# A change to a kernel

A Trainium2 kernel in Tile for eight cores. Each change is traced through the code before it is run; then its result is given, and at the end why.

## The inputs

From the reference program:

~~~python
kernel_name = 'mk_early_fusion_d1_tok_img2048_r4_c209aa'
~~~

The reference program's inputs, by name, type and shape, before any split over the cores:

~~~text
x: bfloat16 [8, 192, 64, 2]
txt: bfloat16 [8, 128, 512]
L0_tok_log_dt: bfloat16 [192]
L0_tok_B_ri: bfloat16 [192, 64, 2]
L0_tok_inv_A_real: bfloat16 [192, 64]
L0_tok_A_imag: bfloat16 [192, 64]
L0_attn_Wq: bfloat16 [512, 512]
L0_attn_Wk: bfloat16 [512, 128]
L0_attn_Wv: bfloat16 [512, 128]
L0_attn_Wo: bfloat16 [512, 512]
L0_ffn_w1: bfloat16 [2048, 512]
L0_ffn_b1: bfloat16 [2048]
L0_ffn_w2: bfloat16 [512, 2048]
L0_ffn_b2: bfloat16 [512]
~~~

## The kernel

This version passes the check below. Parts that the changes do not touch are left out, as marked.

~~~python
import numpy as np
from concourse import mybir, bass
from concourse.masks import make_identity
from concourse.replica_groups import get_cc_xor_peer_info
F32 = mybir.dt.float32
I32 = mybir.dt.int32
BF = mybir.dt.bfloat16
OP = mybir.AluOpType
AF = mybir.ActivationFunctionType
AX = mybir.AxisListType
ALL = [list(range(8))]
CORES = ("core_a", "core_b", "hbm")
MAGIC = 12582912.0
LIMIT = 79
TWO_PI = float(2 * np.pi)
TAGS = {"txn": "a2a_s", "kabs": "sin_", "slowl": "gin1", "slow": "wqn", "ptC0": "u0", "ptA0": "u2", "ptB1": "u1", "ptC1": "u4", "gj0": "wqn", "gj1": "wqn", "gj2": "wqn", "gr0": "xsq", "ktm": "dwt", "xin": "rcx",  "gr1": "rope",
        "tokscr": "wall", "vt": "gin1", "q6": "g1", "gin0": "wqx", "gin2": "gin1", "gin1": "wqx", "gq0": "u2", "gq1": "ptC2", "gq2": "u0", "s1n": "h2b", "s2n": "res", "cpt": "attn"}
def input_shard_spec():
    return {
        "x": (None, CORES, None, None),
        "txt": (CORES, None, None),
        "L0_tok_log_dt": (CORES,),
        "L0_tok_B_ri": (CORES, None, None),
        "L0_tok_inv_A_real": (CORES, None),
        "L0_tok_A_imag": (CORES, None),
        "L0_ffn_w1": (CORES, None),
        "L0_ffn_w2": (None, CORES),
    }
def rope_tables():
    d = np.arange(16)
    theta = (1.0 / 10000.0 ** (2.0 * (np.arange(8, dtype=np.float32)) / 16)).astype(np.float32)
    m = np.arange(320, dtype=np.float32)[None, :] * theta[d // 2][:, None]
    c, s = np.cos(m), np.sin(m)
    even = (d % 2 == 0)[:, None]
    spm = np.where(even, -s, s)
    s2 = np.where(even, s, -s)
    tq = np.tile(np.concatenate([c, s2]), (4, 1))
    k1 = np.tile(np.concatenate([c, c]), (4, 1))
    k2 = np.tile(np.concatenate([spm, s2]), (4, 1))
    return np.ascontiguousarray(np.stack([tq, k1, k2], 1).astype(np.float32))
def slow_tables():
    t = np.zeros((128, 258), np.float32)
    for g in range(4):
        for d in range(16):
            t[32 * g + d, 32 * g + d] = 1
            t[32 * g + 16 + (d ^ 1), 32 * g + d] = 1
            t[32 * g + d, 128] = 1
        t[32 * g + 16, 129] = 1
    t[:, 130:258] = np.triu(np.full((128, 128), -1e30, np.float32), 1)
    return t
def kernel(tc, ins, outs):
    nc = tc.nc
    eng = mybir.EngineType
    lv = np.concatenate([np.arange(8), np.arange(8) * 8, np.arange(8) * 64, np.arange(8) * 64 + 1]).astype(np.float32)
    lv = np.broadcast_to(lv, (128, 32))
    l_d = nc.inline_tensor(np.ascontiguousarray(lv))
    slow_d = nc.inline_tensor(slow_tables())
    rope_d = nc.inline_tensor(rope_tables())
    with tc.sbuf_pool(name="sb", bufs=1) as sb, \
            tc.psum_pool(name="sc", bufs=2) as psc, \
            tc.psum_pool(name="mm", bufs=2) as pmm, \
            tc.psum_pool(name="pv", bufs=1) as ppv, \
            tc.manual_schedule(engines={eng.PE, eng.DVE, eng.Activation, eng.Pool, eng.SP}):
        body(tc, nc, ins, outs[0], sb, psc, pmm, ppv, l_d, rope_d, slow_d)
def body(tc, nc, ins, out, sb, psc, pmm, ppv, l_d, rope_d, slow_d):
    V, S, P, T, D = nc.vector, nc.scalar, nc.gpsimd, nc.tensor, nc.sync
    def tile(shape, dt, name):
        return sb.tile(shape, dt, name=name, tag=TAGS.get(name, name))
    def mmt(shape, dt, name="mm"):
        return pmm.tile(shape, dt, name=name, tag="mm")
    def mul(e, o, a, b):
        e.tensor_tensor(o, a, b, OP.mult)
# ... lines 73 to 80 left out
    won = tile([128, 4, 512], BF, "won")
    txt = tile([128, 512], BF, "txt")
    rope = tile([128, 3, 320], F32, "rope")
    w1n = tile([128, 2, 512], BF, "w1n")
    w2n = tile([128, 4, 256], BF, "w2n")
# ... lines 86 to 88 left out
    S.dma_start(out=sin_[:, 2, :], in_=ins["L0_tok_A_imag"].rearrange("(a b) n -> a (b n)", b=2))
    D.dma_start(out=ldt[:], in_=ins["L0_tok_log_dt"].rearrange("(a b) -> a b", b=2))
    S.dma_start(out=bri[:], in_=ins["L0_tok_B_ri"].rearrange("(a b) n r -> a (b n r)", b=2))
    D.dma_start(out=lrow[:], in_=l_d[:, :])
    S.dma_start(out=xin[:], in_=ins["x"].rearrange("c (a b) n r -> (c a) (b n r)", b=2))
    D.dma_start(out=txt[:], in_=ins["txt"][0])
    D.dma_start(out=wkn[:], in_=ins["L0_attn_Wk"].rearrange("(k p) n -> p k n", p=128))
    D.dma_start(out=wqn[:], in_=ins["L0_attn_Wq"].rearrange("(k p) n -> p k n", p=128))
    D.dma_start(out=w1n[:], in_=ins["L0_ffn_w1"].rearrange("(k p) n -> p k n", p=128))
    D.dma_start(out=w2n[:], in_=ins["L0_ffn_w2"].rearrange("(k p) n -> p k n", p=128))
    D.dma_start(out=wvn[:], in_=ins["L0_attn_Wv"].rearrange("(k p) n -> p k n", p=128))
    D.dma_start(out=rope[:], in_=rope_d[:, :, :])
    D.dma_start(out=won[:], in_=ins["L0_attn_Wo"].rearrange("(k p) n -> p k n", p=128))
    D.dma_start(out=b1r[:], in_=ins["L0_ffn_b1"].rearrange("(o n) -> o n", o=1).to_broadcast([128, 2048]))
    D.dma_start(out=b2r[:], in_=ins["L0_ffn_b2"].rearrange("(o n) -> o n", o=1).to_broadcast([128, 512]))
    csq = tile([128, 1024], BF, "csq")
    csk = tile([128, 640], BF, "csk")
    mrow = tile([128, 320], BF, "mrow")
    V.memset(csq[:].bitcast(F32), 0.0)
    V.memset(csk[:].bitcast(F32), 0.0)
    V.memset(mrow[:].bitcast(F32), 0.0)
    ident = tile([128, 128], BF, "ident")
    make_identity(nc, ident[:])
    ones = tile([128, 128], BF, "ones")
    P.memset(ones[:], 1.0)
    onef = tile([128, 128], F32, "onef")
    P.memset(onef[:], 1.0)
    halfpi = tile([128, 1], F32, "halfpi")
    P.memset(halfpi[:], float(np.pi / 2))
# ... lines 118 to 120 left out
    P.memset(magic[:], MAGIC)
    dmy = tile([128, 2], F32, "dmy")
    P.memset(dmy[:], 0.0)
    gath = tile([128, 7, 3, 512], BF, "gath")
    P.memset(gath[:].rearrange("p a b c -> p (a b c)").bitcast(F32), 0.0)
    S.activation(dmy[:, 1:2], dmy[:, 0:1], AF.Exp)
    identf = tile([128, 128], F32, "identf")
    V.tensor_copy(identf[:], ident[:])
    def warm(n):
        w = ppv.tile([128, 2, 512], F32, name="warm", tag="pv")
        for _ in range(n):
            T.matmul(w[:, 0, :].rearrange("p (a b) -> p a b", a=4), ident[:], ones[:, None, :].to_broadcast([128, 4, 128]),
                     start=True, stop=True)
    V.tensor_copy(sin_[:, 0, :].rearrange("p (b n) -> p b n", b=2), ldt[:].unsqueeze(2).to_broadcast([12, 2, 64]))
    V.tensor_copy(sin_[:, 3:5, :], bri[:].rearrange("p (n r) -> p r n", r=2))
    prm_ps = mmt([128, 5, 12], BF, "prm")
    for i in range(5):
        T.transpose(prm_ps[:, i, :], sin_[:, i, :], ident[0:12, 0:12])
    prm = tile([128, 5, 12], F32, "prm_s")
    V.tensor_copy(prm[:], prm_ps[:])
    cx_ps = mmt([128, 2, 96], BF, "cx")
    xin_v = xin[:].rearrange("p (n r) -> p r n", r=2)
    for i in range(2):
        T.transpose(cx_ps[:, i, :], xin_v[:, i, :], ident[0:96, 0:96])
    ex = tile([128, 2, 12], F32, "ex")
    S.activation(ex[:], prm[:, 0:2, :], AF.Exp)
# ... lines 147 to 156 left out
    mul(P, s_[1], ai, ai)
    P.tensor_tensor(s_[0], s_[0], s_[1], OP.add)
    P.tensor_scalar(s_[0], s_[0], 0.5, None, OP.mult)
    mul(P, s_[3], br, ea)
# ... lines 161 to 163 left out
    mul(P, s_[6], bi, ea)
    P.tensor_tensor(s_[5], s_[5], s_[6], OP.add)
    tsc = tile([128, 8, 32, 12], F32, "tokscr")
    tt, tr, tf, ta, tg, tmag, tsn, tcs = [tsc[:, i] for i in range(8)]
# ... lines 168 to 182 left out
    S.activation(tsn, tf, AF.Sin, scale=TWO_PI)
    S.activation(tcs, ta, AF.Sin, scale=-TWO_PI, bias=halfpi[:])
# ... lines 185 to 225 left out
    for hh in range(2):
# ... lines 227 to 242 left out
    for p12 in range(2):
# ... lines 244 to 247 left out
    xT = tile([128, 4, 320], BF, "xT")
# ... lines 249 to 253 left out
    wk2 = wkx[:].rearrange("p k a g u d -> p k (a g u d)")
    wq2 = wqx[:].rearrange("p k j i g u d -> p k j (i g u d)")
    csv = csk[:, 512:640]
    def wprep(src, dst):
        pt = mmt([128, 4, 128], BF, "pt")
        for k in range(4):
            T.transpose(pt[:, k, :], src(k), ident[:])
        S.copy(dst, pt[:])
    def wprep1():
        for hf in range(2):
            wprep(lambda k: s1n[:, hf, k * 128:(k + 1) * 128],
                  ws[:, 0:1024].rearrange("p (k o) -> p k o", k=4)[:, :, hf * 128:(hf + 1) * 128])
    def wprep2():
        for o in range(2):
            wprep(lambda k: s2n[:, k, o * 128:(o + 1) * 128],
                  ws[:, 1024 + o * 512:1024 + (o + 1) * 512].rearrange("p (k o) -> p k o", k=4))
    def colsum():
        cps = psc.tile([128, 2, 512], F32, name="cps", tag="sc")
        for k in range(4):
            T.matmul(cps[0:1, 0, :], ones[:, 0:1], wk2[:, k, :], start=(k == 0), stop=(k == 3))
            T.matmul(cps[0:1, 1, 0:128], ones[:, 0:1], wvn[:, k, :], start=(k == 0), stop=(k == 3))
        S.mul(csk[0:1, :], cps[0:1].rearrange("p a b -> p (a b)")[:, 0:640], -1.0 / 512)
# ... lines 276 to 280 left out
    ktm = tile([128, 2, 320], BF, "ktm")
    ktn = tile([128, 2, 320], BF, "ktn")
    va = tile([128, 2, 8, 17], BF, "va")
    vb = tile([128, 8, 2, 17], BF, "vb")
# ... lines 285 to 289 left out
    def kproj(s0, n):
        s = slice(s0, s0 + n)
        pk = psc.tile([128, 2, 2, 256], F32, name="pk", tag="sc")
        for p12 in range(2):
            for j in range(2):
                for k in range(4):
                    T.matmul(pk[:, p12, j, 0:n], wk2[:, k, p12 * 256 + j * 128:p12 * 256 + j * 128 + 128], xT[:, k, s],
                             start=(k == 0 and j == 0), stop=False, skip_group_check=True)
        return pk
    def qproj(s0, n, j):
        s = slice(s0, s0 + n)
        pq = psc.tile([128, 4, 256], F32, name="pq", tag="sc")
        for i in range(4):
            for k in range(4):
                T.matmul(pq[:, i, 0:n], wq2[:, k, j, i * 128:i * 128 + 128], xT[:, k, s],
                         start=(k == 0 and i % 2 == 0), stop=(k == 3), skip_group_check=True)
        return pq
    def vproj(k0, kn, hf, pr):
        ks = slice(k0, k0 + kn)
        for k in range(4):
            T.matmul(pr[hf:hf + kn, 0:128], xT[:, k, ks], wvn[:, k, :], start=(k == 0), stop=False, skip_group_check=True)
        if k0 < 192:
            T.matmul(pr[hf:hf + kn, 0:128], mrow[:, ks], csv, start=False, stop=True, skip_group_check=True)
    ts_ = slice(192, 320)
    rbs = tile([128, 320], F32, "rbs")
    S.activation(s1n[:], w1n[:], AF.Sign)
    S.activation(s2n[:], w2n[:], AF.Sign)
    cpq = mmt([128, 512], F32, "cpq")
    for k in range(4):
        T.matmul(cpq[0:1, :], ones[:, 0:1], wqn[:, k, :], start=(k == 0), stop=(k == 3))
    tx_ps = mmt([128, 4, 128], BF, "txp")
    for k in range(4):
        T.transpose(tx_ps[:, k, :], txn[:, k * 128:(k + 1) * 128], ident[:])
    for j in range(2):
        for u in range(2):
            S.mul(csq[0:1, j * 512:(j + 1) * 512].rearrange("p (i g u d) -> p i g u d", i=4, g=4, u=2)[:, :, :, u, :],
                  cpq[0:1, 256 * j:256 * j + 256].rearrange("p (g i d) -> p i g d", g=4, i=4), -1.0 / 512)
    S.copy(xT[:, :, ts_], tx_ps[:])
    P.memset(rk4[:, 2:3], 0.25)
    P.memset(rbs[:, ts_], 1.0)
    wprep1()
    wprep2()
    for k in range(4):
        for j in range(2):
            S.copy(wqx[:, k, j, :, :, 0, :], wqn[:, k, 256 * j:256 * j + 256].rearrange("p (g i d) -> p i g d", g=4, i=4))
    P.tensor_copy(wqf[:, 0:64, 1, :], wqf[:, 0:64, 0, :])
    P.tensor_copy(wqf[:, 64:128, 1, :], wqf[:, 64:128, 0, :])
    pk_t = kproj(192, 128)
    kt_ps = ppv.tile([128, 2, 512], F32, name="kt_ps", tag="pv")
    def ktok(hh):
        for hp in range(6 * hh, 6 * hh + 6):
            for st in range(2):
                vv, qq = ((vre, q6[:, 0]), (vim, q6[:, 2]))[st]
                for be in range(2):
                    for par in range(2):
                        rows = slice(64 * par, 64 * par + 64)
                        qv = qq[rows].rearrange("p (a t) c h -> p a t c h", t=2)[:, :, be, :, hp]
                        T.matmul(kt_ps[64 * be:64 * be + 64, par, hp * 32:hp * 32 + 32].rearrange("p (a c) -> p a c", a=4),
                                 vv[rows, :, hp], qv, start=(st == 0), stop=(st == 1), skip_group_check=True)
        for par in range(2):
            src = kt_ps[:, par, hh * 192:hh * 192 + 192].rearrange("p (h a c) -> p c a h", a=4, c=8)
            dst = a2a_s[:, :, :, 6 * hh:6 * hh + 6, par]
            (V.tensor_copy if par else S.copy)(dst, src)
    ktok(0)
    ktok(1)
    with tc.collective(replica_groups=ALL, shared_outs=[a2a_d[:]], sems=1) as cc:
        (recv,) = cc.sems
        inc = cc.remote_dma_broadcast_einops(a2a_d[:].rearrange("p r a h -> p r (a h)"),
                                             a2a_s[:].rearrange("p s a h t -> p s (a h t)"),
                                             remote_sem=recv, rearrange="R p S f -> S p R f")
# ... lines 360 to 363 left out
    pqt = [qproj(192, 128, 0)]
    V.tensor_tensor(ktm[:, :, ts_], pk_t[:, 0, :, 0:128], rope[:, 1, None, ts_].to_broadcast([128, 2, 128]), OP.mult)
    V.tensor_tensor(ktn[:, :, ts_], pk_t[:, 1, :, 0:128], rope[:, 2, None, ts_].to_broadcast([128, 2, 128]), OP.mult)
    V.tensor_tensor(qT[:, 0, :, ts_], pqt[0][:, :, 0:128], rope[:, 0, None, ts_].to_broadcast([128, 4, 128]), OP.mult)
    colsum()
    pqt.append(qproj(192, 128, 1))
    pr_t = mmt([128, 128], F32, "pr")
    vproj(192, 128, 0, pr_t)
    S.copy(va[:, 1, :, 0:16], pr_t[:].rearrange("p (g d) -> p g d", d=16))
    wall = tile([128, 8, 2064], BF, "wall")
    V.tensor_tensor(kT[:, :, ts_], ktm[:, :, ts_], ktn[:, :, ts_], OP.add)
    V.memset(ws[:, 2048:2064], 0.0)
    V.tensor_copy(ws[:, 2048:2050], wsm[:])
    V.tensor_tensor(ws[:, 2050:2052], wsm[:], ws[:, 2048:2050], OP.subtract)
    with tc.collective(replica_groups=ALL, shared_outs=[wall[:]], sems=1) as cc:
        (recv,) = cc.sems
        inc = cc.remote_dma_broadcast_einops(wall[:], ws[:], remote_sem=recv, repeat="R p f -> S p R f")
        cc.wait_inc(recv, inc, acquire=[wall[:]])
    qtiles = {"A": (0, 128), "B": (128, 64), "C": (192, 128)}
    causal = {"A": [0], "B": [0, 1], "C": [0, 1, 2]}
    ptiles = {}
    def scores(qt, kt, j):
        q0, qn = qtiles[qt]
        if (qt, kt) not in ptiles:
            if kt == 1:
                ptiles[(qt, kt)] = tile([128, 2, 4, 2, qn], BF, f"pt{qt}1")
            else:
                ptiles[(qt, kt)] = tile([128, 2, 4, 4, qn], BF, f"pt{qt}{kt}")
        pt = ptiles[(qt, kt)]
        n = (2 if kt == 1 else 4) * qn
        sps = [psc.tile([128, 2, 512], F32, name="s", tag="sc") for _ in range(2)]
        for g in range(4):
            rows = slice(32 * g, 32 * g + 32)
            ob = sps[g // 2][:, g % 2, 0:n]
            fl = dict(start=True, stop=True, skip_group_check=True)
            if kt == 1:
                for hf in range(2):
                    o = ob[64 * hf:64 * hf + 64].rearrange("p (i q) -> p i q", i=2)
                    T.matmul(o, kT[rows, j, 128:192], qT[rows, j, 2 * hf:2 * hf + 2, q0:q0 + qn], tile_position=(32 * g, 64 * hf), **fl)
            else:
                k0 = 0 if kt == 0 else 192
                o = ob.rearrange("p (i q) -> p i q", i=4)
                T.matmul(o, kT[rows, j, k0:k0 + 128], qT[rows, j, :, q0:q0 + qn], tile_position=(32 * g, 0), **fl)
        for h in range(2):
            dst = pt[:, j, 2 * h:2 * h + 2]
            S.activation(dst.rearrange("p g i q -> p g (i q)"), sps[h][:, :, 0:n], AF.Exp, scale=rk4[:, kt:kt + 1])
            mask(qt, kt, j, h)
    def mask(qt, kt, j, h):
        qn = qtiles[qt][1]
        pt = ptiles[(qt, kt)]
        if (qt, kt) in (("A", 0), ("C", 2)):
            v = pt[:, j, 2 * h:2 * h + 2].rearrange("p g i q -> p (g i) q")
            P.affine_select(v, v, [[0, 8], [1, qn]], OP.is_ge, 0.0, base=0, channel_multiplier=-1)
        if (qt, kt) == ("B", 1):
            for hf in range(2):
                v = pt[64 * hf:64 * hf + 64, j, 2 * h:2 * h + 2].rearrange("p g i q -> p (g i) q")
                P.affine_select(v, v, [[0, 4], [1, qn]], OP.is_ge, 0.0, base=0, channel_multiplier=-1)
    attn = tile([128, 3, 512], BF, "attn")
    rc = tile([128, 3, 2, 16], F32, "rc")
    pvt = {}
    def pv(qt, qi, j):
        q0, qn = qtiles[qt]
        if j == 0:
            pvt[qt] = ppv.tile([128, 2, 512], F32, name="po", tag="pv")
        po = pvt[qt]
        ks = sorted(causal[qt], key=lambda k: (k == {"A": 0, "B": 1, "C": 9}[qt]))
        first = True
        for kt in ks:
            pt = ptiles[(qt, kt)]
            last = kt == ks[-1]
            for g in range(4):
                for i2 in range(2):
                    c0 = (g * 4 + i2 * 2) * 17
                    end = last and g == 3 and i2 == 1
                    if kt == 1:
                        T.matmul(po[0:qn, j, c0:c0 + 34], pt[:, j, g, i2, :], vb[:, 4 * j + g].rearrange("p a e -> p (a e)"),
                                 start=first, stop=end, skip_group_check=True)
                        first = False
                    else:
                        for hf in range(2):
                            T.matmul(po[0:qn, j, c0 + 17 * hf:c0 + 17 * hf + 17], pt[:, j, g, 2 * hf + i2, :],
                                     va[:, 0 if kt == 0 else 1, 4 * j + g, :], start=first, stop=end and hf == 1, skip_group_check=True)
                            first = False
        pov = po[0:qn, j, 0:272].rearrange("p (h e) -> p h e", e=17)
        V.reciprocal(rc[0:qn, qi, j], pov[:, :, 16])
        for hf in range(2):
            o = attn[0:qn, qi, j * 256:(j + 1) * 256].rearrange("p (g f i d) -> p f g i d", g=4, f=2, i=2)[:, hf]
            pin = pov.rearrange("p (g i f) e -> p f g i e", i=2, f=2)[:, hf, :, :, 0:16]
            rin = rc[0:qn, qi, j].rearrange("p (g i f) -> p f g i", i=2, f=2)[:, hf].unsqueeze(3).to_broadcast([qn, 4, 2, 16])
            V.tensor_tensor(o, pin, rin, OP.mult)
    sl = tile([128, 258], F32, "slow")
    mb = tile([128, 128], BF, "slowm")
    mx = tile([128, 3, 2, 4, 4], F32, "slowx")
    ml = tile([128, 3, 2, 4, 128], BF, "slowl")
    def slow():
        S.dma_start(out=sl[:], in_=slow_d[:, :])
        P.memset(ml[:].rearrange("p a b c d -> p (a b c d)").bitcast(F32), 0.0)
        P.memset(mx[:].rearrange("p a b c d -> p (a b c d)"), 0.0)
        V.tensor_copy(mb[:], sl[:, 0:128])
        V.tensor_tensor(kT[:], kT[:], rbs[:, None, :].to_broadcast([128, 2, 320]), OP.mult)
        P.memset(rk4[:], 0.25)
        for qi, (qt, kend, hb) in enumerate((("A", 128, 4), ("B", 192, 2), ("C", 320, 1))):
            q0, qn = qtiles[qt]
            for j in range(2):
                for h0 in range(0, 16, 2 * hb):
                    ps = psc.tile([128, 2, 512], F32, name="s", tag="sc")
                    pv_ = ps[0:qn, :, 0:hb * kend].rearrange("p b (h k) -> p b h k", k=kend)
                    for h in range(h0, h0 + 2 * hb):
                        g, i = divmod(h, 4)
                        rows = slice(32 * g, 32 * g + 32)
                        T.matmul(pv_[:, (h - h0) // hb, h % hb, :], qT[rows, j, i, q0:q0 + qn], kT[rows, j, 0:kend],
                                 start=(h % hb == 0), stop=(h % hb == hb - 1), tile_position=(32 * g, 0), skip_group_check=True)
                    for b in range(2):
                        dg_ = pv_[:, b, :, kend - qn:kend]
                        V.tensor_tensor(dg_, dg_, sl[0:qn, None, 130:130 + qn].to_broadcast([qn, hb, qn]), OP.add)
                    V.tensor_reduce(mx[0:qn, qi, j].rearrange("p g i -> p (g i)")[:, h0:h0 + 2 * hb].rearrange("p (b h) -> p b h", b=2),
                                    pv_, AX.X, OP.max)
                V.tensor_scalar(ml[:, qi, j].rearrange("p i (g r) -> p g i r", g=4)[:, :, :, 16], mx[:, qi, j], -1.0, None, OP.mult)
    def slow2():
        V.tensor_scalar(kT[:], kT[:], sl[:, 128:129], sl[:, 129:130], OP.mult, OP.add)
        for j in range(2):
            for i2 in range(2):
                ps = psc.tile([128, 2, 512], F32, name="s", tag="sc")
                for b in range(2):
                    i = 2 * i2 + b
                    T.matmul(ps[:, b, 0:320], mb[:], qT[:, j, i, :], start=True, stop=False, skip_group_check=True)
                    for qi, (q0, qn) in enumerate(qtiles.values()):
                        T.matmul(ps[:, b, q0:q0 + qn], ml[0:qn, qi, j, i, :], ident[0:qn, 0:qn], start=False, stop=True, skip_group_check=True)
                V.tensor_copy(qT[:, j, 2 * i2:2 * i2 + 2, :], ps[:, :, 0:320])
        for j in range(2):
            scores("C", 2, j)
            scores("A", 0, j)
            scores("C", 0, j)
            scores("C", 1, j)
    tk = slice(0, 192)
    V.tensor_copy(xT[:, :, tk].rearrange("p a (r h) -> p a r h", h=24), a2a_d[:].rearrange("p r a h -> p a r h"))
    V.tensor_tensor(xsq[:, :, tk], xT[:, :, tk], xT[:, :, tk], OP.mult)
    V.tensor_tensor(qT[:, 1, :, ts_], pqt[1][:, :, 0:128], rope[:, 0, None, ts_].to_broadcast([128, 4, 128]), OP.mult)
    fm = tile([128, 4], F32, "fm")
    kabs = tile([128, 2, 320], BF, "kabs")
    st0 = mmt([128, 512], F32, "st")
    for k in range(4):
        T.matmul(st0[0:1, 0:192], ones[:, 0:1], xT[:, k, tk], start=(k == 0), stop=False, skip_group_check=True)
    for t, src in enumerate((xT, xsq)):
        for ci, (k0, kn, hf) in enumerate([(0, 128, 0), (128, 64, 0), (128, 64, 64)]):
            ks = slice(k0, k0 + kn)
            cc0 = 256 + 2 * min(ci, 1)
            for k in range(4):
                T.matmul(st0[hf:hf + kn, cc0 + t:cc0 + t + 1], src[:, k, ks], ones[:, 0:1], start=False, stop=True, skip_group_check=True)
    S.copy(mrow[0:1, tk], st0[0:1, 0:192])
    c4 = tile([128, 2, 2], F32, "c4")
    c5 = tile([128, 2], F32, "c5")
    V.tensor_scalar(c4[:], st0[:, 256:260].rearrange("p (a b) -> p a b", b=2), 1.0 / 512, None, OP.mult)
    V.tensor_tensor(c5[:], c4[:, :, 0], c4[:, :, 0], OP.mult)
    V.scalar_tensor_tensor(c5[:], c4[:, :, 1], 1e-5, c5[:], OP.add, OP.subtract)
    P.tensor_tensor(rcol[:, 0:2], c5[:], mhalf[:], OP.pow)
    V.tensor_scalar(dgf[:, 0, :], identf[:], rcol[:, 0:1], None, OP.mult)
    V.tensor_scalar(dgf[0:64, 1, 0:64], identf[0:64, 0:64], rcol[0:64, 1:2], None, OP.mult)
    P.tensor_scalar(rk4[:, 0:2], rcol[:, 0:2], 0.25, None, OP.mult)
    pk0 = ppv.tile([128, 2, 2, 256], F32, name="pk0", tag="pv")
    for p12 in range(2):
        for j in range(2):
            for k in range(4):
                T.matmul(pk0[:, p12, j, 0:192], wk2[:, k, p12 * 256 + j * 128:p12 * 256 + j * 128 + 128], xT[:, k, tk],
                         start=(k == 0 and j == 0), stop=False, skip_group_check=True)
            T.matmul(pk0[:, p12, j, 0:192], csk[:, p12 * 256 + j * 128:p12 * 256 + j * 128 + 128], mrow[:, tk],
                     start=False, stop=(j == 1), skip_group_check=True)
    shk = [128, 2, 192]
    rb0 = mmt([128, 192], F32, "rb")
    T.matmul(rb0[:, 0:128], onef[:], dgf[:, 0, :], start=True, stop=False, skip_group_check=True)
    T.matmul(rb0[:, 128:192], onef[0:64, :], dgf[0:64, 1, 0:64], start=False, stop=True, skip_group_check=True)
    scores("C", 2, 0)
    V.tensor_copy(rbs[:, tk], rb0[:])
    mul(V, tq[:, tk], rope[:, 0, tk], rbs[:, tk])
    V.tensor_tensor(ktm[:, :, tk], pk0[:, 0, :, 0:192], rope[:, 1, None, tk].to_broadcast(shk), OP.mult)
    V.tensor_tensor(ktn[:, :, tk], pk0[:, 1, :, 0:192], rope[:, 2, None, tk].to_broadcast(shk), OP.mult)
    V.tensor_tensor(kT[:, :, tk], ktm[:, :, tk], ktn[:, :, tk], OP.add)
    mul(P, kabs[:], kT[:], rbs[:, None, :].to_broadcast([128, 2, 320]))
    def qpiece(j, i2):
        pq = mmt([128, 2, 256], F32, "pq")
        for i in range(2):
            c0 = (2 * i2 + i) * 128
            for k in range(4):
                T.matmul(pq[:, i, 0:192], wq2[:, k, j, c0:c0 + 128], xT[:, k, tk], start=(k == 0 and i == 0), stop=False, skip_group_check=True)
            T.matmul(pq[:, i, 0:192], csq[:, j * 512 + c0:j * 512 + c0 + 128], mrow[:, tk], start=False, stop=(i == 1), skip_group_check=True)
        V.tensor_tensor(qT[:, j, 2 * i2:2 * i2 + 2, tk], pq[:, :, 0:192], tq[:, None, tk].to_broadcast(shk), OP.mult)
    qpiece(0, 0)
    qpiece(0, 1)
    scores("C", 2, 1)
    qpiece(1, 0)
    qpiece(1, 1)
    prv = ppv.tile([128, 2, 512], F32, name="prv", tag="pv")
    pr0, pr1 = prv[:, 0], prv[:, 1]
    vproj(0, 128, 0, pr0)
    vproj(128, 64, 0, pr1)
    vproj(128, 64, 64, pr1)
    scores("A", 0, 0)
    scores("A", 0, 1)
    V.tensor_reduce(fm[:, 2:3], kabs[:].rearrange("p a b -> p (a b)"), AX.X, OP.max, apply_absolute_value=True)
    V.tensor_reduce(fm[:, 3:4], qT[:, 1].rearrange("p i q -> p (i q)"), AX.X, OP.max, apply_absolute_value=True)
    V.tensor_reduce(fm[:, 0:1], qT[:, 0].rearrange("p i q -> p (i q)"), AX.X, OP.max, apply_absolute_value=True)
    V.tensor_tensor(fm[:, 1:2], fm[:, 0:1], fm[:, 3:4], OP.max)
    fl_ps = mmt([128, 256], F32, "flp")
    scores("C", 0, 0)
    T.matmul(fl_ps[0:1, 0:128], fm[:, 1:2], identf[:], start=True, stop=False, skip_group_check=True)
    T.matmul(fl_ps[0:1, 128:256], fm[:, 2:3], identf[:], start=False, stop=True, skip_group_check=True)
    fr = tile([128, 4], F32, "fr")
    fli = tile([128, 1], I32, "fli")
    V.tensor_reduce(fr[0:1, 0:2], fl_ps[0:1].rearrange("p (a b) -> p a b", a=2), AX.X, OP.max)
    V.tensor_scalar(fr[0:1, 2:3], fr[0:1, 0:1], fr[0:1, 1:2], 8.0, OP.mult, OP.mult)
    V.tensor_scalar(fli[0:1], fr[0:1, 2:3], 1e6, None, OP.min)
    scores("C", 0, 1)
    V.tensor_scalar(va[:, 0, :, 0:16], pr0[:, 0:128].rearrange("p (g d) -> p g d", d=16), rcol[:, 0:1], None, OP.mult)
    for hf in range(2):
        r = slice(64 * hf, 64 * hf + 64)
        V.tensor_scalar(vb[r, :, hf, 0:16], pr1[r, 0:128].rearrange("p (g d) -> p g d", d=16), rcol[r, 1:2], None, OP.mult)
    et = mybir.EngineType
    big = nc.values_load(fli[0:1, 0:1], engines=[et.PE, et.Activation, et.DVE, et.Pool, et.SP],
                         skip_runtime_bounds_check_because="only compared with a constant")
    with tc.If(big > LIMIT, preferred_fallthrough_block=False):
        slow()
    scores("C", 1, 0)
    scores("C", 1, 1)
    with tc.If(big > LIMIT, preferred_fallthrough_block=False):
        slow2()
    order = ["A", "B", "C"]
    wsr = tile([128, 2], F32, "wsr")
    mw = tile([128, 2], F32, "mw_s")
    h2b = tile([128, 3, 512], F32, "h2b")
    res = tile([128, 3, 512], BF, "res")
    st8 = [dict() for _ in range(3)]
    def wo_a(qi):
        n = qtiles[order[qi]][1]
        pa = mmt([128, 4, 128], BF, "pa")
        for k in range(4):
            T.transpose(pa[:, k, 0:n], attn[0:n, qi, k * 128:(k + 1) * 128], ident[0:n, 0:n])
        aT = tile([128, 4, 128], BF, f"aT{qi}")
        V.tensor_copy(aT[:, :, 0:n], pa[:, :, 0:n])
        st8[qi]["aT"] = aT
    def wo_b(qi):
        qt = order[qi]
        q0, n = qtiles[qt]
        d = st8[qi]
        aT = d["aT"]
        ph = mmt([128, 512], F32, "ph")
        if qt == "C":
            T.matmul(ph[0:n, :], ident[:], txt[:], start=True, stop=False, skip_group_check=True)
        else:
            for k in range(4):
                T.matmul(ph[0:n, k * 128:(k + 1) * 128], xT[:, k, q0:q0 + n], ident[:], start=(k == 0), stop=False, skip_group_check=True)
        for k in range(4):
            T.matmul(ph[0:n, :], aT[:, k, 0:n], won[:, k, :], start=False, stop=(k == 3), skip_group_check=True)
        bst = tile([128, 6], F32, f"bst{qi}")
        mv = tile([128, 2], F32, f"mv{qi}")
        V.bn_stats(bst[0:n], ph[0:n, :])
        V.bn_aggr(mv[0:n], bst[0:n])
        sc_ = tile([128, 20], F32, f"scal{qi}")
        scb = tile([128, 4], BF, f"scalb{qi}")
        d.update(n=n, sc=sc_, scb=scb, c=lambda i: sc_[0:n, i:i + 1], b=lambda i: scb[0:n, i:i + 1])
        col, bcol = d["c"], d["b"]
        P.tensor_scalar(col(1), mv[0:n, 1:2], 512.0 * (1 + 1e-6), 512.0 * 1e-11, OP.mult, OP.add)
        P.tensor_tensor(col(2), col(1), mhalf[0:n, 0:1], OP.pow)
        xcb = tile([128, 512], BF, f"xcb{qi}")
        V.tensor_scalar(xcb[0:n], ph[0:n, :], mv[0:n, 0:1], None, OP.subtract)
        S.copy(h2b[0:n, qi, :], ph[0:n, :])
        P.tensor_tensor(h2b[0:n, qi, :], h2b[0:n, qi, :], b2r[0:n, :], OP.add)
        V.tensor_reduce(col(3), xcb[0:n], AX.X, OP.max, apply_absolute_value=True)
        V.tensor_scalar(col(4), col(3), col(2), 1e-5, OP.mult, OP.max)
        V.reciprocal(col(5), col(4))
        V.tensor_scalar(bcol(0), col(5), col(2), 127.0, OP.mult, OP.mult)
        dg = tile([128, 128], BF, f"dg{qi}")
        V.tensor_scalar(dg[0:n, 0:n], ident[0:n, 0:n], bcol(0), None, OP.mult)
        d["dg1"], d["xcb"] = dg, xcb
    def wo_c(qi):
        d = st8[qi]
        n, col, bcol = d["n"], d["c"], d["b"]
        px = mmt([128, 4, 128], F32, "px")
        for k in range(4):
            T.matmul(px[:, k, 0:n], d["xcb"][0:n, k * 128:(k + 1) * 128], d["dg1"][0:n, 0:n], start=(k == 0), stop=(k == 3), skip_group_check=True)
        xq = tile([128, 4, 128], BF, f"xq{qi}")
        V.tensor_scalar(xq[:, :, 0:n], px[:, :, 0:n], MAGIC, MAGIC, OP.add, OP.subtract)
        d["xq"] = xq
        V.reciprocal(col(6), bcol(0))
        V.tensor_scalar(col(7), col(6), col(2), mw[0:n, 0:1], OP.mult, OP.mult)
        d["gin"] = tile([128, 2048], F32, f"gin{qi}")
        d["g"] = tile([128, 2048], BF, f"g{qi}")
        d["gq"] = tile([128, 16, 128], BF, f"gq{qi}")
    def ffn1(qi, c2):
        d = st8[qi]
        n, col = d["n"], d["c"]
        pf = psc.tile([128, 2, 512], F32, name="pf", tag="sc")
        for h in range(2):
            c = 2 * c2 + h
            for k in range(4):
                T.matmul(pf[0:n, h].rearrange("p (a b) -> p a b", a=2), d["xq"][:, k, 0:n],
                         wall[:, 2 * c:2 * c + 2, k * 256:(k + 1) * 256], start=(k == 0), stop=(k == 3))
        for h in range(2):
            cs = slice(c2 * 1024 + h * 512, c2 * 1024 + h * 512 + 512)
            V.scalar_tensor_tensor(d["gin"][0:n, cs], pf[0:n, h], col(7), b1r[0:n, cs], OP.mult, OP.add)
    def gelu(qi, c2):
        d = st8[qi]
        n, col = d["n"], d["c"]
        cs = slice(c2 * 1024, (c2 + 1) * 1024)
        S.activation(d["g"][0:n, cs], d["gin"][0:n, cs], AF.Gelu)
        V.tensor_reduce(col(9 + c2), d["g"][0:n, cs], AX.X, OP.max, apply_absolute_value=True)
    def quant2(qi):
        d = st8[qi]
        n, col, bcol = d["n"], d["c"], d["b"]
        V.tensor_tensor(col(11), col(9), col(10), OP.max)
        V.tensor_scalar(col(12), col(11), float(1e-5 * np.sqrt(2048.0) * 1e-3), 1.0 / 127, OP.max, OP.mult)
        V.reciprocal(col(18), col(12))
        V.tensor_copy(bcol(1), col(18))
        dg = tile([128, 128], BF, f"dgg{qi}")
        V.tensor_scalar(dg[0:n, 0:n], ident[0:n, 0:n], bcol(1), None, OP.mult)
        d["dg"] = dg
    def sumsq(qi):
        d = st8[qi]
        n, col, bcol = d["n"], d["c"], d["b"]
        gj = tile([128, 2048], BF, f"gj{qi}")
        S.activation(gj[0:n], d["g"][0:n], AF.Square, accum_out=col(13))
        P.tensor_scalar(col(14), col(13), 1.0, 2048.0 * 1e-6, OP.mult, OP.add)
        P.tensor_tensor(col(15), col(14), mhalf[0:n, 0:1], OP.pow)
        V.reciprocal(col(16), bcol(1))
        V.tensor_scalar(col(17), col(16), col(15), mw[0:n, 1:2], OP.mult, OP.mult)
    def gquant(qi, c, pool=False):
        d = st8[qi]
        n = d["n"]
        pg = mmt([128, 4, 128], F32, "pg")
        for k in range(4):
            T.matmul(pg[:, k, 0:n], d["g"][0:n, (4 * c + k) * 128:(4 * c + k + 1) * 128], d["dg"][0:n, 0:n],
                     start=(k == 0), stop=(k == 3), skip_group_check=True)
        dst = d["gq"][:, 4 * c:4 * c + 4, 0:n]
        if pool:
            gr = tile([128, 4, 128], F32, f"gr{c % 2}")
            S.activation(gr[:, :, 0:n], pg[:, :, 0:n], AF.Identity, bias=magic[:])
            P.tensor_scalar(dst, gr[:, :, 0:n], -MAGIC, 1.0, OP.add, OP.mult)
        else:
            V.tensor_scalar(dst, pg[:, :, 0:n], MAGIC, MAGIC, OP.add, OP.subtract)
    def ffn2(qi):
        d = st8[qi]
        n, col = d["n"], d["c"]
        py = ppv.tile([128, 2, 512], F32, name="py", tag="pv")
        for o in range(16):
            T.matmul(py[0:n, 0, :], d["gq"][:, o, 0:n], wall[:, o // 2, 1024 + (o % 2) * 512:1024 + (o % 2) * 512 + 512],
                     start=(o == 0), stop=(o == 15))
        V.scalar_tensor_tensor(res[0:n, qi, :], py[0:n, 0, :], col(17), h2b[0:n, qi, :], OP.mult, OP.add)
    scores("B", 0, 0)
    pv("A", 0, 0)
    scores("B", 0, 1)
    pv("A", 0, 1)
    wo_a(0)
    scores("B", 1, 0)
    scores("B", 1, 1)
    wo_b(0)
    S.activation(dmy[:, 1:2], dmy[:, 0:1], AF.Gelu)
    pv("C", 2, 0)
    V.tensor_reduce(wsr[:], wall[:, :, 2048:2052].rearrange("p r (u t) -> p t r u", t=2), AX.XY, OP.add)
    mw_ps = mmt([128, 2], F32, "mw")
    T.matmul(mw_ps[:], onef[:], wsr[:], start=True, stop=True)
    V.tensor_scalar(mw[:], mw_ps[:], 1.0 / (2048 * 512), None, OP.mult)
    wo_c(0)
    ffn1(0, 0)
    pv("C", 2, 1)
    wo_a(2)
    ffn1(0, 1)
    gelu(0, 0)
    wo_b(2)
    pv("B", 1, 0)
    pv("B", 1, 1)
    gelu(0, 1)
    wo_c(2)
    wo_a(1)
    ffn1(2, 0)
    quant2(0)
    ffn1(2, 1)
    sumsq(0)
    gquant(0, 0)
    gquant(0, 1, True)
    gquant(0, 2)
    gquant(0, 3, True)
    gelu(2, 0)
    wo_b(1)
    gelu(2, 1)
    ffn2(0)
# ... lines 748 to 760 left out
    sumsq(1)
    with tc.collective(replica_groups=ALL, shared_outs=[gath[:]], sems=3) as cc:
        recvs = cc.sems
        def send(qi):
            n = qtiles[order[qi]][1]
            for arm in tc.SwitchCoreId(engines=[mybir.EngineType.Pool], n=128):
                r = arm.logical % 8
# ... lines 768 to 776 left out
        def store(qi):
            q0, n = qtiles[order[qi]]
            D.dma_start(out=out[0, q0:q0 + n, :], in_=res[0:n, qi, :])
            D.dma_start(out=out[1:8, q0:q0 + n, :].rearrange("c s f -> s c f"), in_=gath[0:n, :, qi, :])
# ... lines 781 to 790 left out
~~~

## The check

Each version is built for the chip and then run in the instruction-level simulator with its race detector on. The run must end, and the outputs must be finite and agree with the reference within bounds. A version can fail by a data race, a semaphore race, a deadlock, NaN or inf, wrong values, a read of memory that it has not written, or a refusal by the build. The simulator fills memory that was never written with NaN and refuses most reads of bytes that still belong to an earlier tile. Tile gives a tile its slot at its first write; tiles of one tag take their slots in the order in which the code first writes them, while other ready work may be reordered; a deadlock over slots is found when the kernel is built.

## Change 1, to the kernel above

~~~diff
--- before.py
+++ after.py
@@ -59,7 +59,7 @@
     with tc.sbuf_pool(name="sb", bufs=1) as sb, \
             tc.psum_pool(name="sc", bufs=2) as psc, \
             tc.psum_pool(name="mm", bufs=2) as pmm, \
-            tc.psum_pool(name="pv", bufs=1) as ppv, \
+            tc.psum_pool(name="pv", bufs=2) as ppv, \
             tc.manual_schedule(engines={eng.PE, eng.DVE, eng.Activation, eng.Pool, eng.SP}):
         body(tc, nc, ins, outs[0], sb, psc, pmm, ppv, l_d, rope_d, slow_d)
 def body(tc, nc, ins, out, sb, psc, pmm, ppv, l_d, rope_d, slow_d):
@@ -127,9 +127,9 @@
     identf = tile([128, 128], F32, "identf")
     V.tensor_copy(identf[:], ident[:])
     def warm(n):
-        w = ppv.tile([128, 2, 512], F32, name="warm", tag="pv")
-        for _ in range(n):
-            T.matmul(w[:, 0, :].rearrange("p (a b) -> p a b", a=4), ident[:], ones[:, None, :].to_broadcast([128, 4, 128]),
+        w = psc.tile([128, 2, 512], F32, name="warm", tag="sc")
+        for i in range(n):
+            T.matmul(w[:, i % 2, :].rearrange("p (a b) -> p a b", a=4), ident[:], ones[:, None, :].to_broadcast([128, 4, 128]),
                      start=True, stop=True)
     V.tensor_copy(sin_[:, 0, :].rearrange("p (b n) -> p b n", b=2), ldt[:].unsqueeze(2).to_broadcast([12, 2, 64]))
     V.tensor_copy(sin_[:, 3:5, :], bri[:].rearrange("p (n r) -> p r n", r=2))
@@ -335,8 +335,8 @@
     P.tensor_copy(wqf[:, 0:64, 1, :], wqf[:, 0:64, 0, :])
     P.tensor_copy(wqf[:, 64:128, 1, :], wqf[:, 64:128, 0, :])
     pk_t = kproj(192, 128)
-    kt_ps = ppv.tile([128, 2, 512], F32, name="kt_ps", tag="pv")
     def ktok(hh):
+        kt_ps = ppv.tile([128, 2, 192], F32, name="kt_ps", tag="pv")
         for hp in range(6 * hh, 6 * hh + 6):
             for st in range(2):
                 vv, qq = ((vre, q6[:, 0]), (vim, q6[:, 2]))[st]
@@ -344,10 +344,10 @@
                     for par in range(2):
                         rows = slice(64 * par, 64 * par + 64)
                         qv = qq[rows].rearrange("p (a t) c h -> p a t c h", t=2)[:, :, be, :, hp]
-                        T.matmul(kt_ps[64 * be:64 * be + 64, par, hp * 32:hp * 32 + 32].rearrange("p (a c) -> p a c", a=4),
+                        T.matmul(kt_ps[64 * be:64 * be + 64, par, (hp - 6 * hh) * 32:(hp - 6 * hh) * 32 + 32].rearrange("p (a c) -> p a c", a=4),
                                  vv[rows, :, hp], qv, start=(st == 0), stop=(st == 1), skip_group_check=True)
         for par in range(2):
-            src = kt_ps[:, par, hh * 192:hh * 192 + 192].rearrange("p (h a c) -> p c a h", a=4, c=8)
+            src = kt_ps[:, par].rearrange("p (h a c) -> p c a h", a=4, c=8)
             dst = a2a_s[:, :, :, 6 * hh:6 * hh + 6, par]
             (V.tensor_copy if par else S.copy)(dst, src)
     ktok(0)
@@ -423,9 +423,7 @@
     pvt = {}
     def pv(qt, qi, j):
         q0, qn = qtiles[qt]
-        if j == 0:
-            pvt[qt] = ppv.tile([128, 2, 512], F32, name="po", tag="pv")
-        po = pvt[qt]
+        po = ppv.tile([128, 512], F32, name="po", tag="pv")
         ks = sorted(causal[qt], key=lambda k: (k == {"A": 0, "B": 1, "C": 9}[qt]))
         first = True
         for kt in ks:
@@ -436,15 +434,15 @@
                     c0 = (g * 4 + i2 * 2) * 17
                     end = last and g == 3 and i2 == 1
                     if kt == 1:
-                        T.matmul(po[0:qn, j, c0:c0 + 34], pt[:, j, g, i2, :], vb[:, 4 * j + g].rearrange("p a e -> p (a e)"),
+                        T.matmul(po[0:qn, c0:c0 + 34], pt[:, j, g, i2, :], vb[:, 4 * j + g].rearrange("p a e -> p (a e)"),
                                  start=first, stop=end, skip_group_check=True)
                         first = False
                     else:
                         for hf in range(2):
-                            T.matmul(po[0:qn, j, c0 + 17 * hf:c0 + 17 * hf + 17], pt[:, j, g, 2 * hf + i2, :],
+                            T.matmul(po[0:qn, c0 + 17 * hf:c0 + 17 * hf + 17], pt[:, j, g, 2 * hf + i2, :],
                                      va[:, 0 if kt == 0 else 1, 4 * j + g, :], start=first, stop=end and hf == 1, skip_group_check=True)
                             first = False
-        pov = po[0:qn, j, 0:272].rearrange("p (h e) -> p h e", e=17)
+        pov = po[0:qn, 0:272].rearrange("p (h e) -> p h e", e=17)
         V.reciprocal(rc[0:qn, qi, j], pov[:, :, 16])
         for hf in range(2):
             o = attn[0:qn, qi, j * 256:(j + 1) * 256].rearrange("p (g f i d) -> p f g i d", g=4, f=2, i=2)[:, hf]
@@ -500,6 +498,8 @@
     V.tensor_tensor(xsq[:, :, tk], xT[:, :, tk], xT[:, :, tk], OP.mult)
     V.tensor_tensor(qT[:, 1, :, ts_], pqt[1][:, :, 0:128], rope[:, 0, None, ts_].to_broadcast([128, 4, 128]), OP.mult)
     fm = tile([128, 4], F32, "fm")
+    wsr = tile([128, 2], F32, "wsr")
+    mw = tile([128, 2], F32, "mw_s")
     kabs = tile([128, 2, 320], BF, "kabs")
     st0 = mmt([128, 512], F32, "st")
     for k in range(4):
@@ -520,13 +520,13 @@
     V.tensor_scalar(dgf[:, 0, :], identf[:], rcol[:, 0:1], None, OP.mult)
     V.tensor_scalar(dgf[0:64, 1, 0:64], identf[0:64, 0:64], rcol[0:64, 1:2], None, OP.mult)
     P.tensor_scalar(rk4[:, 0:2], rcol[:, 0:2], 0.25, None, OP.mult)
-    pk0 = ppv.tile([128, 2, 2, 256], F32, name="pk0", tag="pv")
+    pk0 = [ppv.tile([128, 2, 256], F32, name="pk0", tag="pv") for _ in range(2)]
     for p12 in range(2):
         for j in range(2):
             for k in range(4):
-                T.matmul(pk0[:, p12, j, 0:192], wk2[:, k, p12 * 256 + j * 128:p12 * 256 + j * 128 + 128], xT[:, k, tk],
+                T.matmul(pk0[p12][:, j, 0:192], wk2[:, k, p12 * 256 + j * 128:p12 * 256 + j * 128 + 128], xT[:, k, tk],
                          start=(k == 0 and j == 0), stop=False, skip_group_check=True)
-            T.matmul(pk0[:, p12, j, 0:192], csk[:, p12 * 256 + j * 128:p12 * 256 + j * 128 + 128], mrow[:, tk],
+            T.matmul(pk0[p12][:, j, 0:192], csk[:, p12 * 256 + j * 128:p12 * 256 + j * 128 + 128], mrow[:, tk],
                      start=False, stop=(j == 1), skip_group_check=True)
     shk = [128, 2, 192]
     rb0 = mmt([128, 192], F32, "rb")
@@ -535,8 +535,8 @@
     scores("C", 2, 0)
     V.tensor_copy(rbs[:, tk], rb0[:])
     mul(V, tq[:, tk], rope[:, 0, tk], rbs[:, tk])
-    V.tensor_tensor(ktm[:, :, tk], pk0[:, 0, :, 0:192], rope[:, 1, None, tk].to_broadcast(shk), OP.mult)
-    V.tensor_tensor(ktn[:, :, tk], pk0[:, 1, :, 0:192], rope[:, 2, None, tk].to_broadcast(shk), OP.mult)
+    V.tensor_tensor(ktm[:, :, tk], pk0[0][:, :, 0:192], rope[:, 1, None, tk].to_broadcast(shk), OP.mult)
+    V.tensor_tensor(ktn[:, :, tk], pk0[1][:, :, 0:192], rope[:, 2, None, tk].to_broadcast(shk), OP.mult)
     V.tensor_tensor(kT[:, :, tk], ktm[:, :, tk], ktn[:, :, tk], OP.add)
     mul(P, kabs[:], kT[:], rbs[:, None, :].to_broadcast([128, 2, 320]))
     def qpiece(j, i2):
@@ -552,8 +552,7 @@
     scores("C", 2, 1)
     qpiece(1, 0)
     qpiece(1, 1)
-    prv = ppv.tile([128, 2, 512], F32, name="prv", tag="pv")
-    pr0, pr1 = prv[:, 0], prv[:, 1]
+    pr0, pr1 = [ppv.tile([128, 512], F32, name="prv", tag="pv") for _ in range(2)]
     vproj(0, 128, 0, pr0)
     vproj(128, 64, 0, pr1)
     vproj(128, 64, 64, pr1)
@@ -582,16 +581,28 @@
                          skip_runtime_bounds_check_because="only compared with a constant")
     with tc.If(big > LIMIT, preferred_fallthrough_block=False):
         slow()
+    V.tensor_reduce(wsr[:], wall[:, :, 2048:2052].rearrange("p r (u t) -> p t r u", t=2), AX.XY, OP.add)
+    mw_ps = mmt([128, 2], F32, "mw")
+    T.matmul(mw_ps[:], onef[:], wsr[:], start=True, stop=True)
+    V.tensor_scalar(mw[:], mw_ps[:], 1.0 / (2048 * 512), None, OP.mult)
     scores("C", 1, 0)
     scores("C", 1, 1)
     with tc.If(big > LIMIT, preferred_fallthrough_block=False):
         slow2()
     order = ["A", "B", "C"]
-    wsr = tile([128, 2], F32, "wsr")
-    mw = tile([128, 2], F32, "mw_s")
     h2b = tile([128, 3, 512], F32, "h2b")
     res = tile([128, 3, 512], BF, "res")
     st8 = [dict() for _ in range(3)]
+    def wo_r(qi):
+        qt = order[qi]
+        q0, n = qtiles[qt]
+        ph = mmt([128, 512], F32, "ph")
+        if qt == "C":
+            T.matmul(ph[0:n, :], ident[:], txt[:], start=True, stop=False, skip_group_check=True)
+        else:
+            for k in range(4):
+                T.matmul(ph[0:n, k * 128:(k + 1) * 128], xT[:, k, q0:q0 + n], ident[:], start=(k == 0), stop=False, skip_group_check=True)
+        st8[qi]["ph"] = ph
     def wo_a(qi):
         n = qtiles[order[qi]][1]
         pa = mmt([128, 4, 128], BF, "pa")
@@ -601,16 +612,9 @@
         V.tensor_copy(aT[:, :, 0:n], pa[:, :, 0:n])
         st8[qi]["aT"] = aT
     def wo_b(qi):
-        qt = order[qi]
-        q0, n = qtiles[qt]
+        n = qtiles[order[qi]][1]
         d = st8[qi]
-        aT = d["aT"]
-        ph = mmt([128, 512], F32, "ph")
-        if qt == "C":
-            T.matmul(ph[0:n, :], ident[:], txt[:], start=True, stop=False, skip_group_check=True)
-        else:
-            for k in range(4):
-                T.matmul(ph[0:n, k * 128:(k + 1) * 128], xT[:, k, q0:q0 + n], ident[:], start=(k == 0), stop=False, skip_group_check=True)
+        aT, ph = d["aT"], d["ph"]
         for k in range(4):
             T.matmul(ph[0:n, :], aT[:, k, 0:n], won[:, k, :], start=False, stop=(k == 3), skip_group_check=True)
         bst = tile([128, 6], F32, f"bst{qi}")
@@ -623,14 +627,14 @@
         col, bcol = d["c"], d["b"]
         P.tensor_scalar(col(1), mv[0:n, 1:2], 512.0 * (1 + 1e-6), 512.0 * 1e-11, OP.mult, OP.add)
         P.tensor_tensor(col(2), col(1), mhalf[0:n, 0:1], OP.pow)
+        P.tensor_scalar(col(4), col(2), 127.0e5, None, OP.mult)
         xcb = tile([128, 512], BF, f"xcb{qi}")
         V.tensor_scalar(xcb[0:n], ph[0:n, :], mv[0:n, 0:1], None, OP.subtract)
         S.copy(h2b[0:n, qi, :], ph[0:n, :])
         P.tensor_tensor(h2b[0:n, qi, :], h2b[0:n, qi, :], b2r[0:n, :], OP.add)
         V.tensor_reduce(col(3), xcb[0:n], AX.X, OP.max, apply_absolute_value=True)
-        V.tensor_scalar(col(4), col(3), col(2), 1e-5, OP.mult, OP.max)
-        V.reciprocal(col(5), col(4))
-        V.tensor_scalar(bcol(0), col(5), col(2), 127.0, OP.mult, OP.mult)
+        V.reciprocal(col(5), col(3))
+        V.tensor_scalar(bcol(0), col(5), 127.0, col(4), OP.mult, OP.min)
         dg = tile([128, 128], BF, f"dg{qi}")
         V.tensor_scalar(dg[0:n, 0:n], ident[0:n, 0:n], bcol(0), None, OP.mult)
         d["dg1"], d["xcb"] = dg, xcb
@@ -702,36 +706,36 @@
     def ffn2(qi):
         d = st8[qi]
         n, col = d["n"], d["c"]
-        py = ppv.tile([128, 2, 512], F32, name="py", tag="pv")
+        py = ppv.tile([128, 512], F32, name="py", tag="pv")
         for o in range(16):
-            T.matmul(py[0:n, 0, :], d["gq"][:, o, 0:n], wall[:, o // 2, 1024 + (o % 2) * 512:1024 + (o % 2) * 512 + 512],
+            T.matmul(py[0:n], d["gq"][:, o, 0:n], wall[:, o // 2, 1024 + (o % 2) * 512:1024 + (o % 2) * 512 + 512],
                      start=(o == 0), stop=(o == 15))
-        V.scalar_tensor_tensor(res[0:n, qi, :], py[0:n, 0, :], col(17), h2b[0:n, qi, :], OP.mult, OP.add)
+        V.scalar_tensor_tensor(res[0:n, qi, :], py[0:n], col(17), h2b[0:n, qi, :], OP.mult, OP.add)
     scores("B", 0, 0)
     pv("A", 0, 0)
+    pv("A", 0, 1)
     scores("B", 0, 1)
-    pv("A", 0, 1)
+    wo_r(0)
     wo_a(0)
+    pv("C", 2, 0)
+    wo_b(0)
     scores("B", 1, 0)
     scores("B", 1, 1)
-    wo_b(0)
     S.activation(dmy[:, 1:2], dmy[:, 0:1], AF.Gelu)
-    pv("C", 2, 0)
-    V.tensor_reduce(wsr[:], wall[:, :, 2048:2052].rearrange("p r (u t) -> p t r u", t=2), AX.XY, OP.add)
-    mw_ps = mmt([128, 2], F32, "mw")
-    T.matmul(mw_ps[:], onef[:], wsr[:], start=True, stop=True)
-    V.tensor_scalar(mw[:], mw_ps[:], 1.0 / (2048 * 512), None, OP.mult)
+    pv("C", 2, 1)
+    wo_r(2)
+    warm(4)
     wo_c(0)
+    wo_a(2)
     ffn1(0, 0)
-    pv("C", 2, 1)
-    wo_a(2)
+    wo_b(2)
     ffn1(0, 1)
     gelu(0, 0)
-    wo_b(2)
     pv("B", 1, 0)
     pv("B", 1, 1)
     gelu(0, 1)
     wo_c(2)
+    wo_r(1)
     wo_a(1)
     ffn1(2, 0)
     quant2(0)
~~~

### Trace

1. The diff, in order.
 - `ppv` goes from `bufs=1` to `bufs=2`.
 - `warm` moves to tag "sc" and alternates its two banks.
 - `kt_ps` becomes `[128, 2, 192]`, one tile per `ktok` call.
 - `po` becomes one `[128, 512]` tile per `(qt, j)`.
 - `wsr`, `mw` and the mean matmul move ahead of `scores("C", 1, 0)`.
 - `pk0` becomes two `[128, 2, 256]` tiles, `prv` two `[128, 512]` tiles, and `py` one `[128, 512]` tile.
 - `wo_r` splits the residual matmuls off `wo_b`, so `ph` in tag "mm" lives longer.
 - The scale in `bcol(0)` is rewritten through `col(4)`, and the tail calls are reordered.

2. PSUM space. Tag "sc" has 2 slots of 4096 bytes, which is 4 banks. Tag "mm" has 2 slots of one bank. Every printed "pv" tile is now at most 2048 bytes per partition: `kt_ps` is 2·192·4 = 1536, `pk0` is 2·256·4 = 2048, and `po`, `prv` and `py` are 2048. Two slots make 2 banks, and 4 + 2 + 2 = 8. The printed tiles fit the eight banks exactly.

3. `warm` on "sc". `w[:, i % 2, :]` writes 512 fp32, one bank, with `start=True`, and nothing reads it. At `warm(4)` the earlier "sc" tiles are those of `scores("B", 1, ...)`, which their Exp activations consume without depending on anything later, so a slot comes free. Any other call of `warm` lies in left-out lines and is not judged.

4. `kt_ps`. Before, `par` was the middle index of `[128, 2, 512]` fp32, so par 0 and par 1 lay 2048 bytes apart, one bank each. Now par 1 begins at byte 192·4 = 768 and ends at 1536. Both halves share one bank. Does the accumulation survive that? The loop nest is `hp`, then `st`, then `be`, then `par`, with `start=(st == 0), stop=(st == 1)`.

5. First trip, hh=0, hp=0, as the PE executes it, on partitions 0-63 (be=0):
 - st=0, par=0: `start=True`, columns 0-31 written with the real product, bits of columns 0-31 set.
 - st=0, par=1: `start=True`, columns 192-223 written. The Trainium skill's PSUM page states that a first matmul clears the written-bits over the whole 2 KiB bank on each quadrant it writes, leaving the data. The bits of columns 0-31 are now clear; those of 192-223 are set.
 - st=1, par=0: `start=False` onto columns 0-31 with clear bits. It overwrites, so the `vre`·`q6[:, 0]` product is lost and only the `vim`·`q6[:, 2]` product stays.
 - st=1, par=1: bits of 192-223 are still set, so it accumulates properly.
 The be=1 matmuls write partitions 64-127, which are other quadrants, and repeat the same pattern there.

6. Middle and last trips. At hp=3, par=0 uses columns 96-127 and par=1 uses 288-319; the second start again clears the first's bits before st=1. At hp=5, columns 160-191 and 352-383 go the same way. For hh=1, `(hp - 6 * hh) * 32` runs 0 to 160 in a fresh tile, with the same order. Hence all twelve hp lose the first term for par=0. In the earlier layout the two starts fell in different banks, so each st=1 found its own bits set. `skip_group_check=True` passes on every one of these matmuls, so no group check is asked for.

7. A second effect of the shared bank. The operands are `rows = slice(64 * par, 64 * par + 64)`, so par 0 and par 1 are different row tiles writing the same bank and quadrants back to back. The PSUM page warns that such a pair may collide and that software must keep them apart. Tile gives two TensorE instructions queue order only. A bank conflict report is therefore possible here. Whether the race detector models two row tiles of one engine is not shown by the printed lines. The lost sum of step 5 needs no overlap at all.

8. Consequence. `src = kt_ps[:, par]` copies par 0 into `a2a_s[..., 0]` through `S.copy`. That is broadcast to `a2a_d` and becomes `xT[:, :, tk]`, which feeds k, q, v and the residual of queries A and B. Half of the token entries lack their real-part product. The numbers stay finite, since every byte copied has been written: 6·32 = 192 columns per par on both partition halves.

9. `pk0`: for each p12, start comes only at `k == 0 and j == 0`, and j=1 at column 256 finds clear bits and overwrites, all in that p12's own bank. Both tiles are read by the `ktm` and `ktn` products. This closes.

10. `po`: per j one start, `first`, in its own bank. `pov` reads 272 columns and the head loop writes 16·17 = 272. `prv`: `pr1` takes two vproj calls on partitions 0-63 and 64-127, different quadrants, so both starts are harmless.

11. "mm" slots. `wo_r(0)` holds `ph`, `wo_a(0)` takes the other slot, and `wo_b(0)` frees `ph`. Then `wo_r(2)` holds one while `px` of `wo_c(0)` and `pa` of `wo_a(2)` use the other in turn. `wo_r(1)` holds one across `pa` and four `pg` tiles until `wo_b(1)`. Could that cycle? Tile allocates from a free pool, so each `pg` can take the slot the previous one released when its V or S reader finishes. It is slower, yet no cycle follows under that allocation.

12. Scale. The old value was 127·r / max(m·r, 1e-5); the new one is min(127/m, 127e5·r) with `col(4)` = 127e5·r. The two are equal for m > 0. `mw` is written before `wo_c(0)` reads it, and `wall` was acquired by its collective's `cc.wait_inc`. The left-out part of `send` does not bear on this.

13. Weighing. The lost partial sums in `kt_ps` occur on every schedule that follows the written-bits. The row-tile conflict in the same bank is possible and, if detected, would be met at the same matmuls. Ranking the certain fault first, the forecast is finite outputs that disagree with the reference.

Verdict before the run: it gives wrong values (chance of passing: 4 in 100).

### Result

The version failed with a data race.

~~~text
concourse.bass_interp.WorkerRaceCondition: Worker process crashed during simulation: 1 (exit code 1), 2 (exit code 1), 3 (exit code 1), 4 (exit code 1), 5 (exit code 1), 6 (exit code 1), 7 (exit code 1), 8 (exit code 1)
Worker 1 raised bass_rust.PsumBankConflict: PSUM bank conflict (core 0): PE WRITE(kt_ps_363) and the earlier PE WRITE(kt_ps_363) both use PSUM bank 6, partitions 0-31, and nothing orders them: the earlier instruction is PE instruction #96 and engine PE is only synchronized with PE instructions through #46. PSUM collision: two Tensor Engine matmuls from different row tiles (stationary operands at SBUF partitions 0 and 64, tiling mode 64x64) write the same PSUM bank quadrant (partitions 0-63 and 0-63) without ordering. The PE array runs different row tiles of one tiling mode concurrently; on trn [cut]
Prior Instruction I-364 :  PE Matmult wait:S[DVE_88]>=34 out=[dt.float32@kt_ps_363_set:[[384, 64], [1, 32]]] in=[dt.bfloat16@q6_250_set:[[3072, 64], [192, 4], [12, 8]], dt.bfloat16@vt_238_set:[[3072, 64], [12, 64]]] start_tensor_calc=True stop_tensor_calc=False tile_size=(64, 64) tile_position=(0, 0) ldweights=False  layer=timed_kernel
Current Instruction I-365 :  PE Matmult out=[dt.float32@kt_ps_363_set+192:[[384, 64], [1, 32]]] in=[dt.bfloat16@q6_250_set+196608:[[3072, 64], [192, 4], [12, 8]], dt.bfloat16@vt_238_set+196608:[[3072, 64], [12, 64]]] start_tensor_calc=True stop_tensor_calc=False tile_size=(64, 64) tile_position=(64, 0) ldweights=False  layer=timed_kernel
Prior Instruction Traceback:
File "kernel.py", line 64, in kernel
body(tc, nc, ins, outs[0], sb, psc, pmm, ppv, l_d, rope_d, slow_d)
File "kernel.py", line 353, in body
ktok(0)
File "kernel.py", line 347, in ktok
T.matmul(kt_ps[64 * be:64 * be + 64, par, (hp - 6 * hh) * 32:(hp - 6 * hh) 
~~~

## Trying a fix

Step 7 found it: I-364 is par 0 at SBUF partition 0, I-365 is par 1 at partition 64 and column 192, both in kt_ps_363, bank 6, ordered by nothing. Each par needs its own bank, which also ends step 5's cleared bits.

~~~diff
--- before.py
+++ after.py
@@ -337,5 +337,5 @@
     pk_t = kproj(192, 128)
     def ktok(hh):
-        kt_ps = ppv.tile([128, 2, 192], F32, name="kt_ps", tag="pv")
+        kt_ps = [ppv.tile([128, 192], F32, name="kt_ps", tag="pv") for _ in range(2)]
         for hp in range(6 * hh, 6 * hh + 6):
             for st in range(2):
@@ -345,8 +345,8 @@
                         rows = slice(64 * par, 64 * par + 64)
                         qv = qq[rows].rearrange("p (a t) c h -> p a t c h", t=2)[:, :, be, :, hp]
-                        T.matmul(kt_ps[64 * be:64 * be + 64, par, (hp - 6 * hh) * 32:(hp - 6 * hh) * 32 + 32].rearrange("p (a c) -> p a c", a=4),
+                        T.matmul(kt_ps[par][64 * be:64 * be + 64, (hp - 6 * hh) * 32:(hp - 6 * hh) * 32 + 32].rearrange("p (a c) -> p a c", a=4),
                                  vv[rows, :, hp], qv, start=(st == 0), stop=(st == 1), skip_group_check=True)
         for par in range(2):
-            src = kt_ps[:, par].rearrange("p (h a c) -> p c a h", a=4, c=8)
+            src = kt_ps[par][:].rearrange("p (h a c) -> p c a h", a=4, c=8)
             dst = a2a_s[:, :, :, 6 * hh:6 * hh + 6, par]
             (V.tensor_copy if par else S.copy)(dst, src)
~~~

Each tile takes one padded bank and one row tile, so neither the conflict nor the bit clearing remains. Both "pv" slots are now in use per call; `ktok(1)` waits for the copies of `ktok(0)`, which depend on nothing later. The banks still total 4 + 2 + 2 = 8. The later reordering, run for the first time past this point, is the main remaining risk. Chance of passing: 88 in 100.

The patched version passed the check.

The run confirms that with one bank per `par` the conflict is gone and the outputs agree with the reference; the patched version was not run on a chip. The patch cures the fault. It gives up an overlap that the per-call tile allowed: no slot is free for `ktok(1)` until a tile of `ktok(0)` has been copied out.

## Why change 1 failed

The rule, given in the message and on the Trainium skill's PSUM page, is that different row tiles of one tiling mode may not write one bank quadrant unordered. Queue order on the PE does not supply that order. Before the change, the row of `[128, 2, 512]` fp32 gave each `par` a whole 2 KiB bank, so neither the writes nor the `start` flags of the two row tiles met.

A run on a chip would be expected to fail too: the PSUM page measured error 1004 for such pairs at four or more fp32 columns per matmul, and these write 32.

The trace in hindsight. Step 7 found the exact pair but called it only "possible" and left open whether "the race detector models two row tiles of one engine". The PSUM page says outright that such writes raise `PSUM_COLLISION`, and the check includes a race detector. Adjacent matmuls in the `par` loop with nothing between them made this the fault to forecast, at the second matmul of `ktok(0)`.

Step 13 therefore ranked wrongly. The lost sum of step 5 needs `st=1` and shows only in outputs at the end, after the conflict has stopped the run. Step 5's arithmetic follows the page's `first_mm` rule, but the run stopped before it could show (not run).

Step 11's slot release was argued from a free pool; the patched version keeps those calls, builds and passes.

To carry over. When a PSUM tile is shrunk so that an index no longer steps a whole 2 KiB bank, check whether matmuls over that index take operands from different row groups. If they do, in one tiling mode, and their outputs share a quadrant of that bank with nothing ordering them, forecast a bank conflict before any loss from cleared written-bits.
